# Start-up rework of the gated cross-attention and FFN block: split first-group loads, PE warm-up matmuls, early activation table load, first-group keys and values reordered

A Trainium2 kernel in Tile, reviewed for correctness before it was run.

## The reference

~~~python
import numpy as np
import jax
import jax.numpy as jnp
def _softmax(x, axis=-1):
    return jax.nn.softmax(x, axis=axis)
def _gelu(x):
    return jax.nn.gelu(x, approximate=True)
def _silu(x):
    return jax.nn.silu(x)
def _sigmoid(x):
    return jax.nn.sigmoid(x)
def _layernorm(x, axis=-1, eps=1e-05):
    m = jnp.mean(x, axis=axis, keepdims=True)
    v = jnp.var(x, axis=axis, keepdims=True)
    return (x - m) / jnp.sqrt(v + eps)
def _scatter_add(tgt, idx, src, axis=0):
    return tgt.at[idx].add(src)
def _segment_sum(src, seg, n):
    return jax.ops.segment_sum(src, seg, n)
kernel_name = 'mk_flamingo_gated_d1_seqx_r8_e848cc'
def setup_inputs(seed: int=0):
    np.random.seed(seed)
    _w = jnp.asarray
    def _rec_inputs():
        import jax
        import jax.numpy as jnp
        _rk = jax.random.key(seed)
        x = 4.136e-05 + 0.9999 * jax.random.normal(jax.random.fold_in(_rk, 1), (32, 128, 128), jnp.float32)
        _lenS = 128 - jax.random.randint(jax.random.fold_in(_rk, 7), (32,), 0, max(1, 128 // 4) + 1, jnp.int32)
        _lenS2 = 128 - jax.random.randint(jax.random.fold_in(_rk, 8), (32,), 0, max(1, 128 // 4) + 1, jnp.int32)
        _ctx_2048P = jax.random.normal(jax.random.fold_in(_rk, 11), (32, 16, 256), jnp.float32)
        _ctx_2048c = jax.random.dirichlet(jax.random.fold_in(_rk, 511), 0.3 * jnp.ones((16,), jnp.float32), (32, 128))
        _ctx_2048t = jnp.einsum('bsk,bkd->bsd', _ctx_2048c, _ctx_2048P)
        _ctx_2048t = _ctx_2048t * jax.lax.rsqrt(jnp.mean(jnp.square(_ctx_2048t)) + 1e-12) * 0.953939
        ctx_2048 = -0.000392918 + 0.999932 * (_ctx_2048t + 0.3 * jax.random.normal(jax.random.fold_in(_rk, 611), (32, 128, 256), jnp.float32))
        itok_Bx1_68_817 = jax.random.randint(jax.random.fold_in(_rk, 12), (32, 1), 68, 818, jnp.int32)
        _g = jax.random.normal(jax.random.fold_in(_rk, 9001), (2, 1), jnp.float32)
        _g = jnp.sign(_g) * jnp.maximum(jnp.abs(_g), 1.0) + (_g == 0) * 1.0
        g_xattn = _g[0]
        g_ffn = _g[1]
        return (x, ctx_2048, itok_Bx1_68_817, g_xattn, g_ffn)
    x, ctx_2048, itok_Bx1_68_817, g_xattn, g_ffn = _rec_inputs()
    def _L0_xattn_setup():
        import jax, jax.numpy as jnp
        import numpy as np
        UNITS = 128
        NUM_HEADS = 16
        MASK_VALUE = -1000000000000.0
        def _split_heads(x, n):
            B, S, D = x.shape
            return x.reshape(B, S, n, D // n).transpose(0, 2, 1, 3)
        key = jax.random.key(seed)
        k1, k2, k3, k4 = jax.random.split(key, 4)
        B, S = (8, 128)
        memory = jax.random.normal(k1, (B, S, 2 * UNITS), dtype=jnp.float32)
        query = jax.random.normal(k2, (B, S, UNITS), dtype=jnp.float32)
        b = jax.random.normal(k3, (S,), dtype=jnp.float32)
        seq_len = jax.random.randint(k4, (B, 1), 0, S, dtype=jnp.int32)
        return {'memory': memory, 'query': query, 'b': b, 'seq_len': seq_len}
    _L0_xattn_all = _L0_xattn_setup()
    _L0_xattn_in = {k: v for k, v in _L0_xattn_all.items() if k in ('b',)}
    del _L0_xattn_all
    def _L0_ffn_setup():
        import jax, jax.numpy as jnp
        import numpy as np
        B, S, D_MODEL, D_FF, E, R, TOP_K = (4, 256, 128, 512, 8, 16, 2)
        key = jax.random.key(seed)
        ks = jax.random.split(key, 9)
        sd = 1.0 / np.sqrt(D_MODEL)
        return {'hidden_states': jax.random.normal(ks[0], (B, S, D_MODEL), jnp.float32), 'wi': jax.random.normal(ks[1], (D_FF, D_MODEL), jnp.float32) * sd, 'bi': jax.random.normal(ks[2], (D_FF,), jnp.float32) * 0.01, 'wo': jax.random.normal(ks[3], (D_MODEL, D_FF), jnp.float32) * (1.0 / np.sqrt(D_FF)), 'bo': jax.random.normal(ks[4], (D_MODEL,), jnp.float32) * 0.01, 'lora_A': jax.random.normal(ks[5], (E, R, D_MODEL), jnp.float32) * sd, 'lora_B': jax.random.normal(ks[6], (E, D_FF, R), jnp.float32) * 0.02, 'gate_w': jax.random.normal(ks[7], (E, D_MODEL), jnp.float32) * sd, 'gate_b': jax.random.normal(ks[8], (E,), jnp.float32) * 0.01}
    _L0_ffn_all = _L0_ffn_setup()
    _L0_ffn_in = {k: v for k, v in _L0_ffn_all.items() if k in ('wi', 'bi', 'wo', 'bo', 'lora_A', 'lora_B', 'gate_w', 'gate_b')}
    del _L0_ffn_all
    return {'x': x, 'ctx_2048': ctx_2048, 'itok_Bx1_68_817': itok_Bx1_68_817, 'g_xattn': g_xattn, 'g_ffn': g_ffn, 'L0_xattn_b': _L0_xattn_in['b'], 'L0_ffn_wi': _L0_ffn_in['wi'], 'L0_ffn_bi': _L0_ffn_in['bi'], 'L0_ffn_wo': _L0_ffn_in['wo'], 'L0_ffn_bo': _L0_ffn_in['bo'], 'L0_ffn_lora_A': _L0_ffn_in['lora_A'], 'L0_ffn_lora_B': _L0_ffn_in['lora_B'], 'L0_ffn_gate_w': _L0_ffn_in['gate_w'], 'L0_ffn_gate_b': _L0_ffn_in['gate_b']}
def reference(x, ctx_2048, itok_Bx1_68_817, g_xattn, g_ffn, L0_xattn_b, L0_ffn_wi, L0_ffn_bi, L0_ffn_wo, L0_ffn_bo, L0_ffn_lora_A, L0_ffn_lora_B, L0_ffn_gate_w, L0_ffn_gate_b):
    import jax
    import jax.numpy as jnp
    def _L0_xattn_ref(memory, query, b, seq_len):
        import jax, jax.numpy as jnp
        import numpy as np
        UNITS = 128
        NUM_HEADS = 16
        MASK_VALUE = -1000000000000.0
        def _split_heads(x, n):
            B, S, D = x.shape
            return x.reshape(B, S, n, D // n).transpose(0, 2, 1, 3)
        B, S, _ = query.shape
        dh = UNITS // NUM_HEADS
        k_mem, v_mem = jnp.split(memory, 2, axis=2)
        Q = _split_heads(query, NUM_HEADS) * dh ** (-0.5)
        Kh = _split_heads(k_mem, NUM_HEADS)
        Vh = _split_heads(v_mem, NUM_HEADS)
        logits = jnp.einsum('bhqd,bhkd->bhqk', Q, Kh) + b
        valid = (jnp.arange(S)[None, :] < seq_len[:, 0:1]).astype(jnp.float32)
        logits = logits + MASK_VALUE * (1.0 - valid)[:, None, None, :]
        weights = jax.nn.softmax(logits, axis=-1)
        out = jnp.einsum('bhqk,bhkd->bhqd', weights, Vh)
        return out.transpose(0, 2, 1, 3).reshape(B, S, UNITS)
    def _L0_ffn_ref(hidden_states, wi, bi, wo, bo, lora_A, lora_B, gate_w, gate_b):
        import jax, jax.numpy as jnp
        import numpy as np
        B, S, D_MODEL, D_FF, E, R, TOP_K = (4, 256, 128, 512, 8, 16, 2)
        logits = jnp.einsum('bsd,ed->bse', hidden_states, gate_w) + gate_b
        scores = jax.nn.softmax(logits, axis=-1)
        top_v, top_i = jax.lax.top_k(scores, TOP_K)
        val_sum = top_v.sum(axis=-1)
        out = jnp.zeros_like(hidden_states)
        for e in range(E):
            count = (top_i == e).sum(axis=-1).astype(hidden_states.dtype)
            gate = count * val_sum
            inter = jnp.einsum('bsd,fd->bsf', hidden_states, wi) + bi + jnp.einsum('bsr,fr->bsf', jnp.einsum('bsd,rd->bsr', hidden_states, lora_A[e]), lora_B[e])
            h = jax.nn.relu(inter)
            expert_out = jnp.einsum('bsf,df->bsd', h, wo) + bo
            out = out + gate[..., None] * expert_out
        return out
    x = x + jnp.tanh(g_xattn[0]) * _L0_xattn_ref(ctx_2048, _layernorm(x, axis=-1), L0_xattn_b, itok_Bx1_68_817)
    x = x + jnp.tanh(g_ffn[0]) * _L0_ffn_ref(_layernorm(x, axis=-1), L0_ffn_wi, L0_ffn_bi, L0_ffn_wo, L0_ffn_bo, L0_ffn_lora_A, L0_ffn_lora_B, L0_ffn_gate_w, L0_ffn_gate_b)
    return x
_drawn_inputs = setup_inputs
def setup_inputs(seed=0):
    import zlib
    import numpy as np
    out = dict(_drawn_inputs(seed))
    spreads = {}
    factors = {'L0_ffn_bi': 8.0, 'L0_ffn_bo': 6.976, 'L0_ffn_gate_b': 8.0}
    for name, (base, spread) in spreads.items():
        noise = np.random.default_rng([zlib.crc32(name.encode()), seed]).standard_normal(out[name].shape)
        drawn = base * np.exp(spread * noise) if base else spread * noise
        out[name] = jnp.asarray(drawn.astype(out[name].dtype))
    for name, factor in factors.items():
        out[name] = (out[name] * factor).astype(out[name].dtype)
    return out
~~~

## The kernel before

This version passed the check below.

~~~python
from contextlib import ExitStack
import concourse.bass as bass
import concourse.tile as tile
from concourse import mybir
from concourse._compat import with_exitstack
from concourse.masks import make_identity
FP = mybir.dt.float32
I32 = mybir.dt.int32
AF = mybir.ActivationFunctionType
ALU = mybir.AluOpType
AX = mybir.AxisListType
P = 128
B, S, D = 32, 128, 128
H, DH = 16, 8
HS = 16
NS = 4
HB = 2
HH = NS * HB
GB = 4
NGRP = B // GB
E, R, DFF = 8, 16, 512
NFC = DFF // P
EPS = 1e-5
MASK_VALUE = -1.0e12
FP_MIN = 2.0**-126
PLAN = [
    [
        ("logits", 0), ("moments0",), ("relu", 2, 0), ("attend0", 0), ("bias", 2, 2), ("again",),
        ("second", 2, 0), ("turn",), ("bias", 2, 3), ("second", 2, 1), ("max", 0), ("common", 2, 2),
        ("sum", 2, 0), ("own", 2, 2), ("exp", 1),
    ],
    [
        ("logits", 1), ("attended",), ("queries", 0), ("common", 2, 3), ("turned",), ("sum", 2, 1),
        ("normalise",), ("relu", 2, 2), ("queries", 1), ("max", 1), ("result",), ("residual",),
        ("exp", 0), ("second", 2, 2), ("moments1",), ("keys",), ("group_values", -1),
        ("attend1", 1),
    ],
    [
        ("logits", 0), ("max", 0), ("own", 2, 3), ("exp", 1), ("attend0", 0), ("relu", 2, 3),
        ("again",), ("attended",), ("scale", 1), ("turn",), ("queries", 0), ("second", 2, 3),
        ("token", 1, 1), ("token", 1, 0), ("moments0",), ("sum", 2, 3), ("sum", 2, 2), ("turned",),
    ],
    [
        ("logits", 1), ("result",), ("queries", 1), ("out", 2, 0), ("token", 1, 2), ("token", 1, 3),
        ("max", 1), ("bias", 2, 1), ("result_out", 2, 0), ("tokens", 1), ("exp", 0), ("residual",),
        ("moments1",), ("attend1", 1), ("keys",), ("normalise",),
    ],
    [
        ("logits", 0), ("attend0", 0), ("tokens_sb", 1), ("max", 0), ("exp", 1), ("again",),
        ("turn",), ("moments0",), ("attended",), ("project", 1, 1), ("gates", 1, 1),
        ("project", 1, 0), ("gates", 1, 0), ("turned",), ("project_sb", 1, 1), ("normalise",),
        ("out", 2, 1), ("scores", 1), ("result_out", 2, 1), ("exps", 1), ("keys",), ("queries", 0),
        ("softmax", 1),
    ],
    [
        ("logits", 1), ("attend1", 1), ("max", 1), ("queries", 1), ("choice", 1, 0), ("result",),
        ("out", 2, 2), ("residual",), ("exp", 0), ("project_sb", 1, 0), ("moments1",),
        ("common", 1, 1), ("result_out", 2, 2),
    ],
    [
        ("logits", 0), ("max", 0), ("again",), ("exp", 1), ("masked", 1, 0), ("turn",),
        ("moments0",), ("turned",), ("choice", 1, 1), ("attend0", 0), ("features", 1, 0),
        ("features_sb", 1, 0), ("common", 1, 0), ("masked", 1, 1), ("keys",), ("attended",),
        ("queries", 0), ("own", 1, 0), ("group_keys", -2), ("result",),
    ],
    [
        ("logits", 1), ("normalise",), ("attend1", 1), ("features", 1, 1), ("residual",),
        ("moments1",), ("exp", 0), ("weight", 1), ("features_sb", 1, 1), ("own", 1, 1),
        ("relu", 1, 1), ("max", 1), ("bias", 1, 0), ("out", 2, 3), ("queries", 1),
        ("result_out", 2, 3),
    ],
]
END = [
    ("attend0", 0), ("bias", 2, 3), ("relu", 2, 0), ("attended",), ("result",), ("residual",),
    ("second", 2, 1), ("moments1",), ("second", 2, 0), ("common", 2, 2), ("scale", 1),
    ("own", 2, 2), ("token", 1, 1), ("sum", 2, 0), ("token", 1, 0), ("token", 1, 3), ("relu", 2, 2),
    ("common", 2, 3), ("token", 1, 2), ("own", 2, 3), ("sum", 2, 1), ("second", 2, 2),
    ("tokens", 1), ("relu", 2, 3), ("tokens_sb", 1), ("sum", 2, 2), ("second", 2, 3),
    ("project", 1, 1), ("sum", 2, 3), ("gates", 1, 1), ("project", 1, 0), ("bias", 2, 1),
    ("gates", 1, 0), ("common", 1, 1), ("out", 2, 0), ("project_sb", 1, 0), ("bias", 2, 2),
    ("scores", 1), ("exps", 1), ("softmax", 1), ("common", 1, 0), ("out", 2, 1),
    ("project_sb", 1, 1), ("choice", 1, 0), ("masked", 1, 0), ("choice", 1, 1),
    ("result_out", 2, 0), ("masked", 1, 1), ("common", 1, 3), ("weight", 1), ("bias", 1, 3),
    ("features", 1, 0), ("common", 1, 2), ("features_sb", 1, 0), ("own", 1, 0),
    ("result_out", 2, 1), ("features", 1, 1), ("bias", 1, 0), ("out", 2, 2), ("result_out", 2, 2),
    ("own", 1, 2), ("out", 2, 3), ("relu", 1, 2), ("relu", 1, 0), ("own", 1, 1),
    ("features_sb", 1, 1), ("own", 1, 3), ("relu", 1, 1), ("second", 1, 2), ("relu", 1, 3),
    ("second", 1, 0), ("second", 1, 1), ("sum", 1, 2), ("bias", 1, 2), ("sum", 1, 0),
    ("second", 1, 3), ("sum", 1, 1), ("result_out", 2, 3), ("sum", 1, 3), ("out", 1, 1),
    ("bias", 1, 1), ("out", 1, 0), ("result_out", 1, 0), ("out", 1, 2), ("result_out", 1, 1),
    ("out", 1, 3), ("result_out", 1, 2), ("result_out", 1, 3),
]
@with_exitstack
def gated_cross_block_kernel(
    ctx: ExitStack,
    tc: tile.TileContext,
    x: bass.AP,
    ctx_kv: bass.AP,
    seq_len: bass.AP,
    g_xattn: bass.AP,
    g_ffn: bass.AP,
    b_row: bass.AP,
    b_col: bass.AP,
    wi_t: bass.AP,
    bi_c: bass.AP,
    wo_t: bass.AP,
    bo: bass.AP,
    a_t: bass.AP,
    b_t: bass.AP,
    gate_t: bass.AP,
    gate_b: bass.AP,
    out: bass.AP,
):
    nc = tc.nc
    const = ctx.enter_context(tc.tile_pool(name="const", bufs=1))
    xin = ctx.enter_context(tc.tile_pool(name="xin", bufs=5))
    kin = ctx.enter_context(tc.tile_pool(name="kin", bufs=4))
    grp = ctx.enter_context(tc.tile_pool(name="grp", bufs=3))
    bat = ctx.enter_context(tc.tile_pool(name="bat", bufs=3))
    ep = ctx.enter_context(tc.tile_pool(name="ep", bufs=3))
    ffp = ctx.enter_context(tc.tile_pool(name="ffp", bufs=2))
    ps_lg = ctx.enter_context(tc.tile_pool(name="ps_lg", bufs=1, space=bass.MemoryType.PSUM))
    ps_lt = ctx.enter_context(tc.tile_pool(name="ps_lt", bufs=1, space=bass.MemoryType.PSUM))
    ps_av = ctx.enter_context(tc.tile_pool(name="ps_av", bufs=1, space=bass.MemoryType.PSUM))
    ps_sm = ctx.enter_context(tc.tile_pool(name="ps_sm", bufs=3, space=bass.MemoryType.PSUM))
    ctx.enter_context(tc.manual_schedule())
    shared = ps_av.tile([P, 2, 2, P], FP, name="shared")
    def small(shape, name):
        return ps_sm.tile(shape, FP, tag="sm", name=name)
    loaded = {}
    def load(g, keys=nc.sync):
        bs = slice(g * GB, (g + 1) * GB)
        xg = xin.tile([P, GB, D], FP, tag="xg", name=f"xg{g}")
        nc.sync.dma_start(out=xg, in_=x[bs].rearrange("b s d -> s b d"))
        kg = kin.tile([P, GB, D], FP, tag="kg", name=f"kg{g}")
        keys.dma_start(out=kg, in_=ctx_kv[bs, :, 0:D].rearrange("b s d -> s b d"))
        vg = kin.tile([P, GB, D], FP, tag="vg", name=f"vg{g}")
        nc.sync.dma_start(out=vg, in_=ctx_kv[bs, :, D : 2 * D].rearrange("b s d -> s b d"))
        loaded[g] = (xg, kg, vg)
    load(0, nc.scalar)
    len_i = const.tile([P, B], I32, name="len_i")
    nc.scalar.dma_start(out=len_i, in_=seq_len.to_broadcast([P, B]))
    b_key = const.tile([P, 1], FP, name="b_key")
    nc.scalar.dma_start(out=b_key, in_=b_col)
    gates = const.tile([P, 2], FP, name="gates")
    nc.scalar.dma_start(out=gates[:, 0:1], in_=g_xattn.to_broadcast([P, 1]))
    nc.scalar.dma_start(out=gates[:, 1:2], in_=g_ffn.to_broadcast([P, 1]))
    ident = const.tile([P, P], FP, name="ident")
    make_identity(nc, ident)
    nhalf = const.tile([P, GB], FP, name="nhalf")
    nc.vector.memset(nhalf, -0.5)
    kidx = const.tile([P, E], FP, name="kidx")
    nc.gpsimd.iota(kidx, [[1, E]], base=0, channel_multiplier=0, allow_small_or_imprecise_dtypes=True)
    pidx_i = const.tile([P, 1], I32, name="pidx_i")
    nc.gpsimd.iota(pidx_i, [[1, 1]], base=0, channel_multiplier=1)
    row_i = const.tile([P, 1], I32, name="row_i")
    nc.vector.tensor_scalar(row_i, pidx_i, 31, None, ALU.bitwise_and)
    row = const.tile([P, 1], FP, name="row")
    nc.vector.tensor_copy(row, row_i)
    pidx = const.tile([P, 1], FP, name="pidx")
    nc.vector.tensor_copy(pidx, pidx_i)
    head_mask = const.tile([P, HB], FP, name="head_mask")
    nc.vector.tensor_scalar(head_mask[:, 0:1], row, float(HS), None, ALU.is_lt)
    nc.vector.tensor_scalar(head_mask[:, 1:2], row, float(HS), None, ALU.is_ge)
    rev = const.tile([P, E], FP, name="rev")
    nc.vector.tensor_scalar(rev, kidx, -1.0, float(E), ALU.mult, ALU.add)
    qpads, kpads, values = [], [], []
    for i in range(2):
        kpads.append(const.tile([P, GB, H, HS], FP, name=f"kpad{i}"))
        qpads.append(const.tile([P, GB, H, HS], FP, name=f"qpad{i}"))
        values.append(const.tile([P, GB, H, 32], FP, name=f"values{i}"))
    def blank_keys(engine, i):
        engine.memset(kpads[i], 0.0)
        engine.memset(kpads[i].rearrange("p b h c -> p (b h) c")[:, :, DH], 1.0)
    def blank_queries(engine, i):
        engine.memset(qpads[i], 0.0)
        engine.memset(qpads[i].rearrange("p b h c -> p (b h) c")[:, :, DH + 1], 1.0)
    def blank_values(engine, i):
        engine.memset(values[i], 0.0)
        for odd in range(2):
            at = odd * (DH + 1) + DH
            engine.memset(
                values[i].rearrange("p b (h o) e -> p (b h) o e", o=2)[:, :, odd, at : at + 1], 1.0
            )
    blank_keys(nc.gpsimd, 0)
    blank_queries(nc.vector, 0)
    blank_values(nc.vector, 0)
    tg = const.tile([P, 2], FP, name="tg")
    nc.scalar.activation(tg, gates, AF.Tanh)
    len_f = const.tile([P, B], FP, name="len_f")
    some = const.tile([P, B], FP, name="some")
    bias_key = const.tile([P, B], FP, name="bias_key")
    load(1)
    wi_sb = const.tile([P, DFF], FP, name="wi_sb")
    nc.sync.dma_start(out=wi_sb, in_=wi_t)
    wo_sb = const.tile([P, NFC, D], FP, name="wo_sb")
    nc.sync.dma_start(out=wo_sb, in_=wo_t.rearrange("(c p) d -> p c d", p=P))
    ag_sb = const.tile([P, E * R + E], FP, name="ag_sb")
    nc.sync.dma_start(out=ag_sb[:, 0 : E * R], in_=a_t)
    nc.sync.dma_start(out=ag_sb[:, E * R :], in_=gate_t)
    bt_sb = const.tile([P, DFF], FP, name="bt_sb")
    nc.sync.dma_start(out=bt_sb, in_=b_t)
    gb_rep = const.tile([P, E], FP, name="gb_rep")
    nc.sync.dma_start(out=gb_rep, in_=gate_b.to_broadcast([P, E]))
    bi_sb = const.tile([P, NFC], FP, name="bi_sb")
    nc.sync.dma_start(out=bi_sb, in_=bi_c)
    nbi = const.tile([P, NFC], FP, name="nbi")
    bi_rep = const.tile([P, NFC, P], FP, name="bi_rep")
    bo2 = const.tile([P, D], FP, name="bo2")
    nc.sync.dma_start(out=bo2, in_=bo.to_broadcast([P, D]))
    load(2)
    def scale_and_shift(mv, times, flag, name):
        ve = grp.tile([P, GB], FP, tag="ve", name=f"ve_{name}")
        nc.gpsimd.tensor_scalar(ve, mv[:, :, 1], EPS, times, ALU.add, ALU.mult)
        nm = grp.tile([P, GB], FP, tag="nm", name=f"nm_{name}")
        nc.gpsimd.tensor_scalar(nm, mv[:, :, 0], -1.0, 1.0, ALU.mult, ALU.mult)
        rs = grp.tile([P, GB], FP, tag="rs_" + name[:2], name=f"rs_{name}")
        nc.gpsimd.tensor_tensor(rs, ve, nhalf, ALU.pow)
        if flag is not None:
            nc.gpsimd.tensor_tensor(rs, rs, flag, ALU.mult)
        sh = grp.tile([P, GB], FP, tag="sh_" + name[:2], name=f"sh_{name}")
        nc.gpsimd.tensor_tensor(sh, nm, rs, ALU.mult)
        return rs, sh
    def moments(src, mv, i, name):
        st = bat.tile([P, 6], FP, tag="st", name=f"st_{name}")
        nc.vector.bn_stats(st, src)
        nc.vector.bn_aggr(mv[:, i, :], st)
    group = {}
    batch = {}
    def query_moments(n):
        g, i = divmod(n, GB)
        if i == 0:
            xg, kg, vg = loaded[g]
            mv = grp.tile([P, GB, 2], FP, tag="mv1", name=f"mv1_{g}")
            group[g] = dict(xg=xg, kg=kg, vg=vg, mv=mv, q=qpads[g % 2], k=kpads[g % 2], v=values[g % 2])
        moments(group[g]["xg"][:, i, :], group[g]["mv"], i, f"a{n}")
    def lengths():
        nc.vector.tensor_copy(len_f, len_i)
        nc.vector.tensor_scalar(some, len_f, 0.0, None, ALU.is_gt)
        nc.vector.tensor_scalar(bias_key, len_f, pidx, MASK_VALUE, ALU.is_le, ALU.mult)
        nc.vector.tensor_scalar(bias_key, bias_key, b_key, None, ALU.add)
        nc.vector.tensor_tensor(bias_key, bias_key, some, ALU.mult)
    def group_keys(g):
        G = group[g]
        nc.gpsimd.tensor_copy(
            G["k"].rearrange("p b h c -> p (b h) c")[:, :, 0:DH],
            G["kg"].rearrange("p b (h e) -> p (b h) e", e=DH),
        )
        G["rs"], G["sh"] = scale_and_shift(
            G["mv"], float(DH), some[:, g * GB : (g + 1) * GB], f"q_{g}"
        )
        nc.gpsimd.tensor_copy(
            G["k"][:, :, :, DH + 1],
            bias_key[:, g * GB : (g + 1) * GB].unsqueeze(2).to_broadcast([P, GB, H]),
        )
        if g > 1:
            nc.gpsimd.memset(G["q"].rearrange("p b h c -> p (b h) c")[:, :, DH], 0.0)
    def group_values(g):
        G = group[g]
        v = G["v"].rearrange("p b (h o) e -> p (b h) (o e)", o=2)
        step = 32 + DH + 1
        for odd in range(2):
            nc.gpsimd.tensor_scalar(
                v[:, :, odd * step : odd * step + DH],
                G["vg"].rearrange("p b (h o e) -> p (b h) o e", o=2, e=DH)[:, :, odd, :],
                tg[:, 0:1], 1.0, ALU.mult, ALU.mult,
            )
        x1 = grp.tile([P, GB, D], FP, tag="x1", name=f"x1_{g}")
        mv2 = grp.tile([P, GB, 2], FP, tag="mv2", name=f"mv2_{g}")
        G.update(x1=x1, mv2=mv2)
    def normalise(n):
        g, i = divmod(n, GB)
        G = group[g]
        nc.scalar.activation(
            G["q"][:, i, :, 0:DH], G["xg"][:, i, :].rearrange("p (h e) -> p h e", e=DH),
            AF.Identity, scale=G["rs"][:, i : i + 1], bias=G["sh"][:, i : i + 1],
        )
    def half_of(t, i, c):
        return t[:, i, c * HH : (c + 1) * HH, :].rearrange("p h c -> p (h c)")
    def spread(engine, dst, src):
        engine.tensor_tensor(
            dst,
            src.unsqueeze(2).to_broadcast([P, 2, HB, P]),
            head_mask.unsqueeze(1).unsqueeze(3).to_broadcast([P, 2, HB, P]),
            ALU.mult,
        )
    def turn(n):
        g, i = divmod(n, GB)
        G = group[g]
        pt = small([P, 4, P], f"pt{n}")
        for s, t in enumerate((G["k"], G["q"])):
            for c in range(2):
                nc.tensor.transpose(pt[:, 2 * s + c, :], half_of(t, i, c), ident)
        batch[n] = dict(pt=pt)
    def turned(n):
        T = batch[n]
        kq = bat.tile([P, 4, P], FP, tag="kq", name=f"kq{n}", bufs=5)
        nc.scalar.copy(kq, T.pop("pt"))
        T["kq"] = kq
    def keys_by_head(n):
        ks = bat.tile([P, 2, HB, P], FP, tag="ks", name=f"ks{n}")
        spread(nc.gpsimd, ks, batch[n]["kq"][:, 0:2, :])
        batch[n]["ks"] = ks
    def by_strip(dst, lhs, rhs, half):
        return [
            [
                lambda r=slice(32 * s, 32 * s + 32), d=dst[:, s % 2, c], c=c: nc.tensor.matmul(
                    d, lhsT=lhs[r, c, :], rhs=rhs[r, c], start=True, stop=True
                )
                for c in range(2)
            ]
            for s in (2 * half, 2 * half + 1)
        ]
    def logits(n, half):
        T = batch[n]
        pool, tag = (ps_lt, "lt") if n < 2 and half == 1 else (ps_lg, "lg")
        lg = pool.tile([P, 2, 2, HB, S], FP, tag=tag, name=f"lg{n}_{half}")
        T["lg", half] = lg
        return by_strip(lg, T["kq"][:, 2:4, :], T["ks"], half)
    def maxima(n, half):
        g, i = divmod(n, GB)
        lg = batch[n].pop(("lg", half))
        nc.vector.tensor_reduce(
            group[g]["q"][:, i, :, DH].rearrange("p (c s j) -> p s c j", c=2, s=NS)[
                :, 2 * half : 2 * half + 2
            ],
            lg, AX.X, ALU.max, negate=True,
        )
    def turn_again(n):
        g, i = divmod(n, GB)
        for c in range(2):
            nc.tensor.transpose(shared[:, 1, c, :], half_of(group[g]["q"], i, c), ident)
    def queries_by_head(n, head):
        if head == 0:
            batch[n]["qs"] = bat.tile([P, 2, HB, P], FP, tag="qs", name=f"qs{n}")
            nc.scalar.mul(batch[n]["qs"][:, :, 0, :], shared[:, 1], head_mask[:, 0:1])
        else:
            nc.vector.tensor_scalar(
                batch[n]["qs"][:, :, 1, :], shared[:, 1], head_mask[:, 1:2], None, ALU.mult
            )
    def weights(n, half):
        T = batch[n]
        lt = ps_lt.tile([P, 2, 2, HB, P], FP, tag="lt", name=f"lt{n}_{half}")
        T["lt", half] = lt
        return by_strip(lt, T["kq"][:, 0:2, :], T["qs"], half)
    def products(t, half):
        strips = logits(t + 2, half) if inside(t + 2) else []
        strips += weights(t, 1 - half) if inside(t) else []
        for ms in zip(*strips):
            for m in ms:
                m()
    def exponentials(n, half):
        lt = batch[n].pop(("lt", half))
        e = ep.tile([P, HH, P], FP, tag="e", name=f"e{n}_{half}")
        nc.scalar.activation(e, lt.rearrange("p s c j q -> p (s c j) q"), AF.Exp)
        batch[n]["e", half] = e
    def attend(n, half):
        g, i = divmod(n, GB)
        e = batch[n].pop(("e", half))
        for odd in range(2):
            for j in range(HH // 2):
                s, c = 2 * half + j // 2, j % 2
                nc.tensor.matmul(
                    shared[32 * j : 32 * j + 32, 0, half, :],
                    lhsT=group[g]["v"][:, i, HH * c + HB * s + odd, :], rhs=e[:, 2 * j + odd, :],
                    start=(odd == 0), stop=(odd == 1),
                )
    def attended(n):
        avs = bat.tile([P, 2, P], FP, tag="avs", name=f"avs{n}")
        nc.scalar.copy(avs, shared[:, 0])
        batch[n]["avs"] = avs
    def turn_result(n):
        avt = small([P, 4, P], f"avt{n}")
        for half in range(2):
            nc.tensor.transpose(
                avt[:, 0:2, 64 * half : 64 * half + 64].rearrange("p c (s e) -> p s c e", e=32),
                batch[n]["avs"][:, half, :], ident,
            )
        batch[n]["avt"] = avt
    def residual(n):
        g, i = divmod(n, GB)
        G = group[g]
        avt = batch.pop(n)["avt"]
        av = avt[:, 0:2, :].rearrange("p c (j e) -> p (c j) e", e=32)[:, :, 0 : 2 * DH + 2]
        av = av.rearrange("p h (o e) -> p h o e", o=2)
        rd = bat.tile([P, H // 2, 2], FP, tag="rd", name=f"rd{n}")
        nc.vector.reciprocal(rd, av[:, :, :, DH])
        at = avt[:, 2, :]
        nc.vector.tensor_tensor(
            at.rearrange("p (h o e) -> p h o e", o=2, e=DH),
            av[:, :, :, 0:DH], rd.unsqueeze(3).to_broadcast([P, H // 2, 2, DH]), ALU.mult,
        )
        nc.vector.tensor_tensor(G["x1"][:, i, :], at, G["xg"][:, i, :], ALU.add)
    def residual_moments(n):
        g, i = divmod(n, GB)
        moments(group[g]["x1"][:, i, :], group[g]["mv2"], i, f"b{n}")
    def output_bias():
        nc.scalar.mul(nbi, bi_sb, -1.0)
        nc.scalar.copy(bi_rep, bi_sb.unsqueeze(2).to_broadcast([P, NFC, P]))
        pb = small([P, D], "pb")
        for c in range(NFC):
            nc.tensor.matmul(
                pb, lhsT=bi_rep[:, c, :], rhs=wo_sb[:, c, :], start=(c == 0), stop=(c == NFC - 1)
            )
        nc.vector.scalar_tensor_tensor(bo2, bo2, 2.0, pb, ALU.mult, ALU.add)
    def ffn_scale(g):
        G = group[g]
        G["rs2"], G["sh2"] = scale_and_shift(G["mv2"], 1.0, None, f"f_{g}")
        G["x2"] = ffp.tile([P, GB, D], FP, tag="x2", name=f"x2_{g}")
    def ffn_token(g, i):
        G = group[g]
        nc.scalar.activation(
            G["x2"][:, i, :], G["x1"][:, i, :], AF.Identity,
            scale=G["rs2"][:, i : i + 1], bias=G["sh2"][:, i : i + 1],
        )
    def ffn_turn(g):
        G = group[g]
        G["px"] = small([P, GB, P], f"px{g}")
        for i in range(GB):
            nc.tensor.transpose(G["px"][:, i, :], G["x2"][:, i, :], ident)
    def ffn_turned(g):
        G = group[g]
        G["xt"] = ffp.tile([P, GB, P], FP, tag="xt", name=f"xt{g}")
        nc.scalar.copy(G["xt"], G.pop("px"))
        G["z"] = ffp.tile([P, GB, E * R], FP, tag="z", name=f"z{g}")
        G["sc"] = grp.tile([P, GB, E], FP, tag="sc", name=f"sc_{g}")
    def ffn_project(g, part):
        G = group[g]
        pz = small([P, 2, E * R + E], f"pz{g}_{part}")
        for k in range(2):
            nc.tensor.matmul(
                pz[:, k, :], lhsT=G["xt"][:, 2 * part + k, :], rhs=ag_sb, start=True, stop=True
            )
        G["pz", part] = pz
    def ffn_gate_logits(g, part):
        G = group[g]
        nc.vector.tensor_tensor(
            G["sc"][:, 2 * part : 2 * part + 2, :], G["pz", part][:, :, E * R :],
            gb_rep.unsqueeze(1).to_broadcast([P, 2, E]), ALU.add,
        )
    def ffn_projected(g, part):
        G = group[g]
        nc.scalar.copy(G["z"][:, 2 * part : 2 * part + 2, :], G["pz", part][:, :, 0 : E * R])
    def over_e(t):
        return t.unsqueeze(2).to_broadcast([P, GB, E])
    def wide(tag, g):
        return grp.tile([P, GB, E], FP, tag=tag, name=f"{tag}_{g}")
    def thin(tag, g):
        return grp.tile([P, GB], FP, tag=tag, name=f"{tag}_{g}")
    def ffn_scores(g):
        sc = group[g]["sc"]
        mx = thin("mx", g)
        nc.vector.tensor_reduce(mx, sc, AX.X, ALU.max)
        nc.vector.tensor_tensor(sc, sc, over_e(mx), ALU.subtract)
    def ffn_exp(g):
        nc.scalar.activation(group[g]["sc"], group[g]["sc"], AF.Exp)
    def ffn_softmax(g):
        sc = group[g]["sc"]
        sm = thin("sm", g)
        nc.vector.tensor_reduce(sm, sc, AX.X, ALU.add)
        nc.vector.reciprocal(sm, sm)
        nc.vector.tensor_tensor(sc, sc, over_e(sm), ALU.mult)
        nc.vector.scalar_tensor_tensor(sc, sc, FP_MIN, sc, ALU.is_ge, ALU.mult)
    def ffn_choice(g, k):
        G = group[g]
        sc = G["sc"]
        v, c, hot = thin(f"v{k}", g), thin(f"c{k}", g), wide(f"hot{k}", g)
        nc.vector.tensor_reduce(v, sc, AX.X, ALU.max)
        nc.vector.tensor_tensor(hot, sc, over_e(v), ALU.is_equal)
        nc.vector.tensor_tensor(hot, hot, rev.unsqueeze(1).to_broadcast([P, GB, E]), ALU.mult)
        nc.vector.tensor_reduce(c, hot, AX.X, ALU.max)
        nc.vector.tensor_tensor(hot, hot, over_e(c), ALU.is_equal)
        G[f"v{k}"], G[f"hot{k}"] = v, hot
        if k == 0:
            nc.vector.scalar_tensor_tensor(sc, hot, -2.0, sc, ALU.mult, ALU.add)
        else:
            nc.vector.tensor_tensor(hot, hot, G["hot0"], ALU.subtract)
    def ffn_gate(g):
        G = group[g]
        w = thin("w", g)
        nc.gpsimd.tensor_tensor(w, G["v0"], G["v1"], ALU.add)
        nc.gpsimd.tensor_scalar(w, w, tg[:, 1:2], 1.0, ALU.mult, ALU.mult)
        G["w"] = w
    def ffn_bias(g, i):
        G = group[g]
        wb = bat.tile([P, D], FP, tag="wb", name=f"wb{g}_{i}")
        nc.gpsimd.tensor_scalar(wb, bo2, G["w"][:, i : i + 1], 1.0, ALU.mult, ALU.mult)
        nc.gpsimd.tensor_tensor(G["x1"][:, i, :], G["x1"][:, i, :], wb, ALU.add)
    def ffn_masked(g, k):
        G = group[g]
        zm = ffp.tile([P, GB, E * R], FP, tag=f"zm{k}", name=f"zm{g}_{k}")
        nc.gpsimd.tensor_tensor(
            zm.rearrange("p b (e r) -> p (b e) r", r=R),
            G["z"].rearrange("p b (e r) -> p (b e) r", r=R),
            G[f"hot{k}"].rearrange("p b e -> p (b e)").unsqueeze(2).to_broadcast([P, GB * E, R]),
            ALU.mult,
        )
        G["zm", k] = zm
    def ffn_features(g, k):
        G = group[g]
        pzt = small([P, GB, P], f"pzt{g}_{k}")
        for i in range(GB):
            nc.tensor.transpose(pzt[:, i, :], G["zm", k][:, i, :], ident)
        G["pzt", k] = pzt
    def ffn_featured(g, k):
        G = group[g]
        G["zt", k] = ffp.tile([P, GB, P], FP, tag=f"zt{k}", name=f"zt{g}_{k}")
        nc.scalar.copy(G["zt", k], G.pop(("pzt", k)))
        if k == 0:
            G["h"] = ffp.tile([P, NFC, GB * P], FP, tag="h", name=f"h{g}")
    def hidden(ph, weights, c, rows, **flags):
        nc.tensor.matmul(
            ph, lhsT=weights[:, c * P : (c + 1) * P], rhs=rows.rearrange("p b t -> p (b t)"), **flags
        )
    def ffn_common(g, c):
        if g < NGRP - 1:
            ph = small([P, GB * P], f"ph{g}_{c}")
        elif c == 0:
            ph = ps_lg.tile([P, 2, GB * P], FP, tag="lg", name=f"ph{g}_lg")
            group[g]["ph", 3] = ph[:, 1, :]
            ph = ph[:, 0, :]
        elif c == 1:
            ph = ps_lt.tile([P, 2, GB * P], FP, tag="lt", name=f"ph{g}_lt")[:, 0, :]
        elif c == 2:
            ph = shared.rearrange("p a c q -> p (a c q)")
        else:
            ph = group[g]["ph", 3]
        hidden(ph, wi_sb, c, group[g]["xt"], start=True, stop=False)
        group[g]["ph", c] = ph
    def ffn_own(g, c):
        G = group[g]
        hidden(G["ph", c], bt_sb, c, G["zt", 0], start=False, stop=True)
    def ffn_relu(g, c):
        G = group[g]
        r = ffp.tile([P, GB * P], FP, tag="r0", name=f"r{g}_{c}_0", bufs=4)
        nc.scalar.activation(r, G["ph", c], AF.Relu, bias=bi_sb[:, c : c + 1])
        G["r", c] = r
    def ffn_second(g, c):
        G = group[g]
        hidden(G["ph", c], bt_sb, c, G["zt", 1], start=False, stop=True, skip_group_check=True)
    def ffn_sum(g, c):
        G = group[g]
        nc.vector.scalar_tensor_tensor(
            G["h"][:, c, :], G.pop(("ph", c)), nbi[:, c : c + 1], G.pop(("r", c)), ALU.max, ALU.add
        )
    def ffn_out(g, i):
        G = group[g]
        po = small([P, D], f"po{g}_{i}")
        for c in range(NFC):
            nc.tensor.matmul(
                po, lhsT=G["h"][:, c, i * P : (i + 1) * P], rhs=wo_sb[:, c, :],
                start=(c == 0), stop=(c == NFC - 1),
            )
        G["po", i] = po
    def ffn_result(g, i):
        G = group[g]
        if i == 0:
            G["y"] = ffp.tile([P, GB, D], FP, tag="y", name=f"y{g}")
        nc.vector.scalar_tensor_tensor(
            G["y"][:, i, :], G.pop(("po", i)), G["w"][:, i : i + 1], G["x1"][:, i, :],
            ALU.mult, ALU.add,
        )
        if g == NGRP - 1:
            nc.sync.dma_start(out=out[g * GB + i], in_=G["y"][:, i, :])
        elif i == GB - 1:
            nc.sync.dma_start(out=out[g * GB : (g + 1) * GB].rearrange("b s d -> s b d"), in_=G["y"])
    def inside(n):
        return 0 <= n < B
    batch_steps = dict(
        logits=(products, None), exp=(exponentials, 0), max=(maxima, 2), attend0=(attend, -1),
        attend1=(attend, 0), attended=(attended, -1), normalise=(normalise, 4), turn=(turn, 3),
        turned=(turned, 3), keys=(keys_by_head, 3), again=(turn_again, 1),
        queries=(queries_by_head, 1), result=(turn_result, -1), residual=(residual, -1),
        moments1=(residual_moments, -1), moments0=(query_moments, 2 * GB),
    )
    group_steps = dict(
        group_keys=group_keys, group_values=group_values, scale=ffn_scale, token=ffn_token,
        tokens=ffn_turn, tokens_sb=ffn_turned, project=ffn_project, gates=ffn_gate_logits,
        project_sb=ffn_projected, scores=ffn_scores, exps=ffn_exp, softmax=ffn_softmax,
        choice=ffn_choice, masked=ffn_masked, weight=ffn_gate, bias=ffn_bias,
        features=ffn_features, features_sb=ffn_featured, common=ffn_common, own=ffn_own,
        relu=ffn_relu, second=ffn_second, sum=ffn_sum, out=ffn_out, result_out=ffn_result,
    )
    def step(t, name, *args):
        if name in batch_steps:
            do, ahead = batch_steps[name]
            if ahead is None:
                do(t, *args)
            elif inside(t + ahead):
                do(t + ahead, *args)
        else:
            back, *args = args
            g = t // GB - back
            if 0 <= g < NGRP:
                group_steps[name](g, *args)
    for i in range(GB):
        query_moments(i)
    lengths()
    group_keys(0)
    blank_queries(nc.vector, 1)
    blank_keys(nc.vector, 1)
    for t in range(-GB, B):
        r = t % GB
        if r == 0 and 3 <= t // GB + 3 < NGRP:
            load(t // GB + 3)
        for half in range(2):
            for what in PLAN[2 * r + half]:
                step(t, *what)
        if t == -1:
            blank_values(nc.gpsimd, 1)
        if t == 3:
            output_bias()
    for what in END:
        step(B, *what)
def kernel(**inputs):
    import numpy as _np
    import concourse.bacc as _bacc
    import concourse.tile as _tile
    from concourse import mybir as _mybir
    from concourse.bass_utils import run_bass_kernel_spmd as _run
    a = {k: _np.asarray(v) for k, v in inputs.items()}
    ins = {
        "x": a["x"],
        "ctx": a["ctx_2048"],
        "seq_len": a["itok_Bx1_68_817"].reshape(1, B),
        "g_xattn": a["g_xattn"].reshape(1, 1),
        "g_ffn": a["g_ffn"].reshape(1, 1),
        "b_row": a["L0_xattn_b"].reshape(1, S),
        "b_col": a["L0_xattn_b"].reshape(S, 1),
        "wi_t": a["L0_ffn_wi"].T,
        "bi_c": a["L0_ffn_bi"].reshape(NFC, P).T,
        "wo_t": a["L0_ffn_wo"].T,
        "bo": a["L0_ffn_bo"].reshape(1, D),
        "a_t": a["L0_ffn_lora_A"].reshape(E * R, D).T,
        "b_t": a["L0_ffn_lora_B"].transpose(0, 2, 1).reshape(E * R, DFF),
        "gate_t": a["L0_ffn_gate_w"].T,
        "gate_b": a["L0_ffn_gate_b"].reshape(1, E),
    }
    nc = _bacc.Bacc("TRN2", target_bir_lowering=False, num_devices=1)
    arrays, args = {}, []
    for name, v in ins.items():
        v = _np.ascontiguousarray(v)
        arrays[f"in_{name}_dram"] = v
        args.append(nc.dram_tensor(f"in_{name}_dram", v.shape, _mybir.dt.from_np(v.dtype), kind="ExternalInput").ap())
    args.append(nc.dram_tensor("out_0_dram", (B, S, D), FP, kind="ExternalOutput").ap())
    with _tile.TileContext(nc) as tc:
        gated_cross_block_kernel(tc, *args)
    r = _run(nc, [arrays], core_ids=[0])
    return r.results[0]["out_0_dram"]
~~~

## The change

The change shortens the time before the first batch can be processed. Batch 0 of the first group is loaded, normalised and keyed ahead of the other three, and eighteen dummy matmuls keep the PE busy while data arrives. A throwaway Tanh brings in the activation table before the gates have landed. The real gate Tanh, the clearing of the first value buffer and the first group's value preparation move later, off the critical start.

~~~diff
--- before.py
+++ after.py
@@ -14,8 +14,9 @@
 H, DH = 16, 8
 HS = 16
 NS = 4
 HB = 2
+NIDLE = 18
 HH = NS * HB
 GB = 4
 NGRP = B // GB
 E, R, DFF = 8, 16, 512
@@ -127,29 +128,43 @@
     shared = ps_av.tile([P, 2, 2, P], FP, name="shared")
     def small(shape, name):
         return ps_sm.tile(shape, FP, tag="sm", name=name)
     loaded = {}
-    def load(g, keys=nc.sync):
-        bs = slice(g * GB, (g + 1) * GB)
-        xg = xin.tile([P, GB, D], FP, tag="xg", name=f"xg{g}")
-        nc.sync.dma_start(out=xg, in_=x[bs].rearrange("b s d -> s b d"))
-        kg = kin.tile([P, GB, D], FP, tag="kg", name=f"kg{g}")
-        keys.dma_start(out=kg, in_=ctx_kv[bs, :, 0:D].rearrange("b s d -> s b d"))
-        vg = kin.tile([P, GB, D], FP, tag="vg", name=f"vg{g}")
-        nc.sync.dma_start(out=vg, in_=ctx_kv[bs, :, D : 2 * D].rearrange("b s d -> s b d"))
-        loaded[g] = (xg, kg, vg)
-    load(0, nc.scalar)
+    def load(g, first=None):
+        if first is not False:
+            xg = xin.tile([P, GB, D], FP, tag="xg", name=f"xg{g}")
+            kg = kin.tile([P, GB, D], FP, tag="kg", name=f"kg{g}")
+            vg = kin.tile([P, GB, D], FP, tag="vg", name=f"vg{g}")
+            loaded[g] = (xg, kg, vg)
+        xg, kg, vg = loaded[g]
+        part = {None: slice(0, GB), True: slice(0, 1), False: slice(1, GB)}[first]
+        bs = slice(g * GB + part.start, g * GB + part.stop)
+        nc.sync.dma_start(out=xg[:, part, :], in_=x[bs].rearrange("b s d -> s b d"))
+        keys = nc.scalar if first is False else nc.sync
+        keys.dma_start(out=kg[:, part, :], in_=ctx_kv[bs, :, 0:D].rearrange("b s d -> s b d"))
+        if first is not True:
+            bs = slice(g * GB, (g + 1) * GB)
+            nc.sync.dma_start(out=vg, in_=ctx_kv[bs, :, D : 2 * D].rearrange("b s d -> s b d"))
     len_i = const.tile([P, B], I32, name="len_i")
     nc.scalar.dma_start(out=len_i, in_=seq_len.to_broadcast([P, B]))
     b_key = const.tile([P, 1], FP, name="b_key")
     nc.scalar.dma_start(out=b_key, in_=b_col)
+    load(0, True)
+    load(0, False)
     gates = const.tile([P, 2], FP, name="gates")
     nc.scalar.dma_start(out=gates[:, 0:1], in_=g_xattn.to_broadcast([P, 1]))
     nc.scalar.dma_start(out=gates[:, 1:2], in_=g_ffn.to_broadcast([P, 1]))
+    idle = const.tile([P, P], FP, name="idle")
+    nc.vector.memset(idle, 0.0)
     ident = const.tile([P, P], FP, name="ident")
     make_identity(nc, ident)
     nhalf = const.tile([P, GB], FP, name="nhalf")
     nc.vector.memset(nhalf, -0.5)
+    busy = small([P, P], "busy")
+    for _ in range(NIDLE):
+        nc.tensor.matmul(busy, lhsT=idle, rhs=idle, start=True, stop=True)
+    tg = const.tile([P, 2], FP, name="tg")
+    nc.scalar.activation(tg, nhalf[:, 0:2], AF.Tanh)
     kidx = const.tile([P, E], FP, name="kidx")
     nc.gpsimd.iota(kidx, [[1, E]], base=0, channel_multiplier=0, allow_small_or_imprecise_dtypes=True)
     pidx_i = const.tile([P, 1], I32, name="pidx_i")
     nc.gpsimd.iota(pidx_i, [[1, 1]], base=0, channel_multiplier=1)
@@ -183,11 +198,8 @@
                 values[i].rearrange("p b (h o) e -> p (b h) o e", o=2)[:, :, odd, at : at + 1], 1.0
             )
     blank_keys(nc.gpsimd, 0)
     blank_queries(nc.vector, 0)
-    blank_values(nc.vector, 0)
-    tg = const.tile([P, 2], FP, name="tg")
-    nc.scalar.activation(tg, gates, AF.Tanh)
     len_f = const.tile([P, B], FP, name="len_f")
     some = const.tile([P, B], FP, name="some")
     bias_key = const.tile([P, B], FP, name="bias_key")
     load(1)
@@ -208,20 +220,22 @@
     bi_rep = const.tile([P, NFC, P], FP, name="bi_rep")
     bo2 = const.tile([P, D], FP, name="bo2")
     nc.sync.dma_start(out=bo2, in_=bo.to_broadcast([P, D]))
     load(2)
-    def scale_and_shift(mv, times, flag, name):
-        ve = grp.tile([P, GB], FP, tag="ve", name=f"ve_{name}")
-        nc.gpsimd.tensor_scalar(ve, mv[:, :, 1], EPS, times, ALU.add, ALU.mult)
-        nm = grp.tile([P, GB], FP, tag="nm", name=f"nm_{name}")
-        nc.gpsimd.tensor_scalar(nm, mv[:, :, 0], -1.0, 1.0, ALU.mult, ALU.mult)
-        rs = grp.tile([P, GB], FP, tag="rs_" + name[:2], name=f"rs_{name}")
-        nc.gpsimd.tensor_tensor(rs, ve, nhalf, ALU.pow)
+    def scale_and_shift(mv, times, flag, name, p=slice(0, GB), made=None):
+        made = {} if made is None else made
+        if p.start == 0:
+            for t in ("ve", "nm", "rs", "sh"):
+                tag = t if t in ("ve", "nm") else f"{t}_{name[:2]}"
+                made[t] = grp.tile([P, GB], FP, tag=tag, name=f"{t}_{name}")
+        ve, nm, rs, sh = (made[t][:, p] for t in ("ve", "nm", "rs", "sh"))
+        nc.gpsimd.tensor_scalar(ve, mv[:, p, 1], EPS, times, ALU.add, ALU.mult)
+        nc.gpsimd.tensor_scalar(nm, mv[:, p, 0], -1.0, 1.0, ALU.mult, ALU.mult)
+        nc.gpsimd.tensor_tensor(rs, ve, nhalf[:, p], ALU.pow)
         if flag is not None:
-            nc.gpsimd.tensor_tensor(rs, rs, flag, ALU.mult)
-        sh = grp.tile([P, GB], FP, tag="sh_" + name[:2], name=f"sh_{name}")
+            nc.gpsimd.tensor_tensor(rs, rs, flag[:, p], ALU.mult)
         nc.gpsimd.tensor_tensor(sh, nm, rs, ALU.mult)
-        return rs, sh
+        return made["rs"], made["sh"]
     def moments(src, mv, i, name):
         st = bat.tile([P, 6], FP, tag="st", name=f"st_{name}")
         nc.vector.bn_stats(st, src)
         nc.vector.bn_aggr(mv[:, i, :], st)
@@ -241,19 +255,20 @@
         nc.vector.tensor_scalar(bias_key, bias_key, b_key, None, ALU.add)
         nc.vector.tensor_tensor(bias_key, bias_key, some, ALU.mult)
     def group_keys(g):
         G = group[g]
-        nc.gpsimd.tensor_copy(
-            G["k"].rearrange("p b h c -> p (b h) c")[:, :, 0:DH],
-            G["kg"].rearrange("p b (h e) -> p (b h) e", e=DH),
-        )
-        G["rs"], G["sh"] = scale_and_shift(
-            G["mv"], float(DH), some[:, g * GB : (g + 1) * GB], f"q_{g}"
-        )
-        nc.gpsimd.tensor_copy(
-            G["k"][:, :, :, DH + 1],
-            bias_key[:, g * GB : (g + 1) * GB].unsqueeze(2).to_broadcast([P, GB, H]),
-        )
+        parts = (slice(0, 1), slice(1, GB)) if g == 0 else (slice(0, GB),)
+        for p in parts:
+            nc.gpsimd.tensor_copy(
+                G["k"][:, p].rearrange("p b h c -> p (b h) c")[:, :, 0:DH],
+                G["kg"][:, p].rearrange("p b (h e) -> p (b h) e", e=DH),
+            )
+            n = slice(g * GB + p.start, g * GB + p.stop)
+            nc.gpsimd.tensor_copy(
+                G["k"][:, p, :, DH + 1],
+                bias_key[:, n].unsqueeze(2).to_broadcast([P, p.stop - p.start, H]),
+            )
+            scale_and_shift(G["mv"], float(DH), some[:, g * GB : (g + 1) * GB], f"q_{g}", p, G)
         if g > 1:
             nc.gpsimd.memset(G["q"].rearrange("p b h c -> p (b h) c")[:, :, DH], 0.0)
     def group_values(g):
         G = group[g]
@@ -563,8 +578,11 @@
         if g == NGRP - 1:
             nc.sync.dma_start(out=out[g * GB + i], in_=G["y"][:, i, :])
         elif i == GB - 1:
             nc.sync.dma_start(out=out[g * GB : (g + 1) * GB].rearrange("b s d -> s b d"), in_=G["y"])
+    def later_values(g):
+        if g > 0:
+            group_values(g)
     def inside(n):
         return 0 <= n < B
     batch_steps = dict(
         logits=(products, None), exp=(exponentials, 0), max=(maxima, 2), attend0=(attend, -1),
@@ -573,9 +591,9 @@
         queries=(queries_by_head, 1), result=(turn_result, -1), residual=(residual, -1),
         moments1=(residual_moments, -1), moments0=(query_moments, 2 * GB),
     )
     group_steps = dict(
-        group_keys=group_keys, group_values=group_values, scale=ffn_scale, token=ffn_token,
+        group_keys=group_keys, group_values=later_values, scale=ffn_scale, token=ffn_token,
         tokens=ffn_turn, tokens_sb=ffn_turned, project=ffn_project, gates=ffn_gate_logits,
         project_sb=ffn_projected, scores=ffn_scores, exps=ffn_exp, softmax=ffn_softmax,
         choice=ffn_choice, masked=ffn_masked, weight=ffn_gate, bias=ffn_bias,
         features=ffn_features, features_sb=ffn_featured, common=ffn_common, own=ffn_own,
@@ -592,12 +610,14 @@
             back, *args = args
             g = t // GB - back
             if 0 <= g < NGRP:
                 group_steps[name](g, *args)
-    for i in range(GB):
+    query_moments(0)
+    lengths()
+    for i in range(1, GB):
         query_moments(i)
-    lengths()
     group_keys(0)
+    blank_values(nc.vector, 0)
     blank_queries(nc.vector, 1)
     blank_keys(nc.vector, 1)
     for t in range(-GB, B):
         r = t % GB
@@ -605,8 +625,11 @@
             load(t // GB + 3)
         for half in range(2):
             for what in PLAN[2 * r + half]:
                 step(t, *what)
+        if t == -3:
+            nc.scalar.activation(tg, gates, AF.Tanh)
+            group_values(0)
         if t == -1:
             blank_values(nc.gpsimd, 1)
         if t == 3:
             output_bias()
~~~

## The check

The check is the build for the chip, then a run in the instruction-level simulator with its race detector on. The run must end, and the outputs must be finite and agree with the reference within bounds. The ways it can end:

A. it passes
B. a data race: two accesses to the same memory (SBUF, PSUM or DRAM) that nothing orders, a PSUM bank conflict among them
C. a semaphore race: a wait that different increments can meet, or an increment or clear that is not ordered with a wait and can change what the wait sees
D. deadlock or hang: instructions wait on each other for ever, whether the build finds the cycle, the simulator stops, or the run times out
E. NaN or inf turns up in an output or on the way
F. wrong values: finite, but they differ from the reference by more than the check allows
G. a read of memory that was never written or still holds another tile's data, or an access out of bounds
H. the build refuses the kernel: no space, an operand or instruction that the hardware rules do not allow, or a check of the builder such as low-precision accumulation
I. the chip stops the program with an error

## The review, before the run

**Gate `tg` (first suspicion).** It is now written twice. The first write is `nc.scalar.activation(tg, nhalf[:, 0:2], AF.Tanh)`, a dummy value. The real one is `nc.scalar.activation(tg, gates, AF.Tanh)` at the end of t = -3. Any read between the two would give finite wrong values.

- The readers are `group_values` and `ffn_gate`. In the plan, `("group_values", -1)` gives g = t//4 + 1, so t = -4 yields g = 0.
- `later_values` drops that call, and `group_values(0)` follows the real Tanh at t = -3.
- The next call is g = 1 at t = 0. `ffn_gate` first runs for g = 0 at t = 7. No reader sees the dummy.
- The dummy's input `nhalf` is memset earlier on VectorE, so nothing unwritten is read.

**Value buffer 0.** `blank_values(nc.vector, 0)` now sits after `group_keys(0)`, still ahead of `group_values(0)` in program order. Tile therefore orders the Pool writes after the memsets. The first reader is `attend1` at t = 0. `x1` and `mv2`, made in `group_values(0)`, are first used by `residual(0)` and `moments1` at t = 1. `values[1]` is blanked at t = -1 and filled at t = 0, as before.

**Split loads.** `load(0, True)` makes all three tiles and fills batch 0 of `xg` and `kg`. `load(0, False)` fetches the tiles from `loaded[0]`, writes batches 1 to 3, and writes all of `vg`. Together they cover 0:1 and 1:4, with no gap or overlap. With `first=None`, the slice is 0:4 for all three tiles on the sync queue, as before. `load(4)` at t = 4 reuses the `kg0` and `vg0` slots; their last readers are `group_keys(0)` and `group_values(0)` at t = -3. `xg0` is last read at t = 4 and its slot is needed at t = 8.

**`scale_and_shift` in parts.** For g = 0 the parts are 0:1 and 1:4. Tiles are created only when `p.start == 0` and kept in `G`, so the second part writes the remaining columns of the same four tiles. `normalise` reads `G["rs"]` and `G["sh"]`, which `made=G` stores. The keys `ve`, `nm`, `rs` and `sh` collide with nothing in `G`. `ffn_scale` passes no `made`, gets a fresh dict and uses the returned pair. Tags come out identical (`rs_q_`, `sh_f_`).

**Shapes in `group_keys`.** `G["k"][:, p]` merges b and h: the b stride is 256 = 16×16. For `kg`, it is 128 = 16×8. Both merges are legal for 1 or 3 batches. The bias broadcast uses `p.stop - p.start`, matching `bias_key[:, n]`. All four moments are emitted before `group_keys(0)`, and `lengths()` also precedes it.

**PSUM.** `busy` takes one `sm` slot of three; the pools still use 1 + 2 + 2 + 3 = 8 banks. Every matmul has `start=True, stop=True` and reads `idle`, which is memset. The tile has no reader after the last dummy matmul, so its slot frees early. Later tiles still share the three slots. Reuse starts with a PE write behind PE writes, and no later matmul accumulates onto what `busy` left.

**Deadlock.** PE's dummy matmuls wait only on VectorE's `idle` memset, which waits on nothing. Pool waits on VectorE's moments and lengths; VectorE waits on DMAs and the early Pool iotas. The ACT queue issues its DMAs before the dummy Tanh. No cycle appears.

**Space and numerics.** `idle` adds 512 bytes per partition to roughly 170 KiB, inside the about 208 KiB of usable SBUF that the Trainium skill's page "SBUF — State Buffer" gives. The arithmetic per element is the same as before; only order and grouping differ.

**Least trusted place:** the partial writes and reads of `xg`, `kg`, `mv`, `ve` and `rs` for group 0, which rely on dependency tracking for slices of one tile. The earlier version already relied on that for `mv[:, i, :]` and `gates[:, 0:1]`.

Chances: A 93%, B 1.5%, C 0.5%, D 1.5%, E 0.5%, F 1%, G 1%, H 1%, I 0%.

Forecast: A

## The result

The version passed the check. It also gave the right result on a Trainium2 chip.

## An earlier try

An earlier version of this change gave wrong values:

~~~text
output 0 (32, 128, 128): relative error 2.215e-01 (under 2e-2 is asked for); farthest at (3, 33, 61): -4.707061767578125 for -0.5084699392318726
~~~

From that version to this one:

~~~diff
--- before.py
+++ after.py
@@ -221,19 +221,20 @@
     bo2 = const.tile([P, D], FP, name="bo2")
     nc.sync.dma_start(out=bo2, in_=bo.to_broadcast([P, D]))
     load(2)
-    def scale_and_shift(mv, times, flag, name, parts=(slice(0, GB),)):
-        ve = grp.tile([P, GB], FP, tag="ve", name=f"ve_{name}")
-        nm = grp.tile([P, GB], FP, tag="nm", name=f"nm_{name}")
-        rs = grp.tile([P, GB], FP, tag="rs_" + name[:2], name=f"rs_{name}")
-        sh = grp.tile([P, GB], FP, tag="sh_" + name[:2], name=f"sh_{name}")
-        for p in parts:
-            nc.gpsimd.tensor_scalar(ve[:, p], mv[:, p, 1], EPS, times, ALU.add, ALU.mult)
-            nc.gpsimd.tensor_scalar(nm[:, p], mv[:, p, 0], -1.0, 1.0, ALU.mult, ALU.mult)
-            nc.gpsimd.tensor_tensor(rs[:, p], ve[:, p], nhalf[:, p], ALU.pow)
-            if flag is not None:
-                nc.gpsimd.tensor_tensor(rs[:, p], rs[:, p], flag[:, p], ALU.mult)
-            nc.gpsimd.tensor_tensor(sh[:, p], nm[:, p], rs[:, p], ALU.mult)
-        return rs, sh
+    def scale_and_shift(mv, times, flag, name, p=slice(0, GB), made=None):
+        made = {} if made is None else made
+        if p.start == 0:
+            for t in ("ve", "nm", "rs", "sh"):
+                tag = t if t in ("ve", "nm") else f"{t}_{name[:2]}"
+                made[t] = grp.tile([P, GB], FP, tag=tag, name=f"{t}_{name}")
+        ve, nm, rs, sh = (made[t][:, p] for t in ("ve", "nm", "rs", "sh"))
+        nc.gpsimd.tensor_scalar(ve, mv[:, p, 1], EPS, times, ALU.add, ALU.mult)
+        nc.gpsimd.tensor_scalar(nm, mv[:, p, 0], -1.0, 1.0, ALU.mult, ALU.mult)
+        nc.gpsimd.tensor_tensor(rs, ve, nhalf[:, p], ALU.pow)
+        if flag is not None:
+            nc.gpsimd.tensor_tensor(rs, rs, flag[:, p], ALU.mult)
+        nc.gpsimd.tensor_tensor(sh, nm, rs, ALU.mult)
+        return made["rs"], made["sh"]
     def moments(src, mv, i, name):
         st = bat.tile([P, 6], FP, tag="st", name=f"st_{name}")
         nc.vector.bn_stats(st, src)
@@ -261,13 +262,12 @@
                 G["k"][:, p].rearrange("p b h c -> p (b h) c")[:, :, 0:DH],
                 G["kg"][:, p].rearrange("p b (h e) -> p (b h) e", e=DH),
             )
-        G["rs"], G["sh"] = scale_and_shift(
-            G["mv"], float(DH), some[:, g * GB : (g + 1) * GB], f"q_{g}", parts
-        )
-        nc.gpsimd.tensor_copy(
-            G["k"][:, :, :, DH + 1],
-            bias_key[:, g * GB : (g + 1) * GB].unsqueeze(2).to_broadcast([P, GB, H]),
-        )
+            n = slice(g * GB + p.start, g * GB + p.stop)
+            nc.gpsimd.tensor_copy(
+                G["k"][:, p, :, DH + 1],
+                bias_key[:, n].unsqueeze(2).to_broadcast([P, p.stop - p.start, H]),
+            )
+            scale_and_shift(G["mv"], float(DH), some[:, g * GB : (g + 1) * GB], f"q_{g}", p, G)
         if g > 1:
             nc.gpsimd.memset(G["q"].rearrange("p b h c -> p (b h) c")[:, :, DH], 0.0)
     def group_values(g):
@@ -579,6 +579,9 @@
             nc.sync.dma_start(out=out[g * GB + i], in_=G["y"][:, i, :])
         elif i == GB - 1:
             nc.sync.dma_start(out=out[g * GB : (g + 1) * GB].rearrange("b s d -> s b d"), in_=G["y"])
+    def later_values(g):
+        if g > 0:
+            group_values(g)
     def inside(n):
         return 0 <= n < B
     batch_steps = dict(
@@ -589,7 +592,7 @@
         moments1=(residual_moments, -1), moments0=(query_moments, 2 * GB),
     )
     group_steps = dict(
-        group_keys=group_keys, group_values=group_values, scale=ffn_scale, token=ffn_token,
+        group_keys=group_keys, group_values=later_values, scale=ffn_scale, token=ffn_token,
         tokens=ffn_turn, tokens_sb=ffn_turned, project=ffn_project, gates=ffn_gate_logits,
         project_sb=ffn_projected, scores=ffn_scores, exps=ffn_exp, softmax=ffn_softmax,
         choice=ffn_choice, masked=ffn_masked, weight=ffn_gate, bias=ffn_bias,
@@ -625,6 +628,7 @@
                 step(t, *what)
         if t == -3:
             nc.scalar.activation(tg, gates, AF.Tanh)
+            group_values(0)
         if t == -1:
             blank_values(nc.gpsimd, 1)
         if t == 3:
~~~

## Which parts matter

Each of these was run through the same check:

- the change without its part at lines 152 to 189 (from `kidx = const.tile([P, E], FP, name="kidx")`) of the kernel before: passed the check

## Why

**The gate scalar `tg`.** This is the riskiest place, and the earlier try shows the slip. `tg` is first written by `nc.scalar.activation(tg, nhalf[:, 0:2], AF.Tanh)`, which puts tanh(-0.5), about -0.46, in both columns. The real value comes from `nc.scalar.activation(tg, gates, AF.Tanh)`, which stands in the loop after both plan halves of t = -3.

`group_values` multiplies the values by `tg[:, 0:1]`. The plan holds `("group_values", -1)` in `PLAN[1]`, so at t = -4 it would act on g = -4 // 4 + 1 = 0. That is one trip before the real write. Tile orders accesses as the code writes them, so such a read takes the dummy, correctly synchronised and wrong.

The earlier try already had the dummy and the late Tanh; both are unchanged in the diff between the tries. It still mapped `group_values=group_values` and had no call after the Tanh. Its output was finite with relative error 2.215e-01, farthest at (3, 33, 61). Index 3 is the last batch of group 0, the only group reached early, since g = 1 runs at t = 0. The reference's |gate| is at least 1, so its |tanh| is at least 0.76 and the dummy cannot match it.

The passing version adds `if g > 0:` in `later_values` and places `group_values(0)` directly after the real Tanh. `ffn_gate`, the reader of `tg[:, 1:2]`, first runs at t = 7, so the FFN gate was right in both tries.

The same diff also moves the `bias_key` copy into the part loop and rearranges `scale_and_shift`. By reading, both forms write the same columns with the same values. No run separates these edits from the move of `group_values(0)`; the arithmetic singles out the move.

**Value buffer 0.** `blank_values(nc.vector, 0)` now follows `group_keys(0)` but still precedes the loop, so it comes before `group_values(0)`. The first reader is `attend1` at t = 0. A blank placed after `group_values(0)` would have zeroed the values (not run).

**Split tiles of group 0.** `if first is not False:` makes `xg`, `kg` and `vg` once, and `if p.start == 0:` makes `ve`, `nm`, `rs` and `sh` once. The slices 0:1 and 1:4 then fill the same tiles, except `vg`, which one DMA fills whole. Passing `G` as `made` stores `rs` and `sh` where `normalise` looks for them. Without the `p.start` test, the second part would make a new `rs` whose column 0 nothing writes, and `normalise(0)` would read it (not run).

**Warm-up.** `busy` takes one of three `sm` slots. Every one of the 18 matmuls has `start=True, stop=True` and reads the zeroed `idle`. Later PSUM users begin with their own start or a transpose, so nothing adds onto `busy`.

**The run with a part left out.** The part at lines 152 to 189 covers the warm-up matmuls, the dummy Tanh, and the removal of the early `blank_values(nc.vector, 0)` and early real Tanh. Without it, `tg` holds the real value from the start, buffer 0 is blanked twice, and the check passes. So the split loads, split keys and late `group_values(0)` stand without the dummy. That run has no dummy to misread, so it does not test the `tg` order.

No timing is shown, so whether the start became faster is not settled.

## On a chip

The chip run reported gave the right result for its inputs. What these runs leave open is the gain: whether 18 matmuls of zeros bring the PE to its full clock in time. The Trainium skill's page "TensorE: Matmul & The Clock Gate" ties that clock to about 3.4 µs of activity in a free-running window, and no timing is shown.

## The review in hindsight

The forecast was right. The deciding step was the first suspicion: `tg` "is now written twice", so any read between the two writes "would give finite wrong values". The review then computed that `("group_values", -1)` at t = -4 yields g = 0 and found that `later_values` drops that call. It also placed the FFN gate's first read at t = 7. The earlier try failed with finite wrong values, farthest off in batch 3, as that hazard predicts when the filter is missing.

The named least trusted place, partial writes of group 0's tiles, was not where the earlier try broke. That ranking was reasonable for the version under review, because the `tg` order had already been closed by counting trips.

## What to carry to other kernels

When a change first fills a buffer with a throwaway value and moves the real write later, list every reader and count the loop trip of its first read, plan offsets included. Automatic dependency tracking follows the order of the code, so an early reader gets the placeholder with no race to report and, where the placeholder is finite as here, the output can be finite and wrong. An error whose farthest point lies in the first group is a hint to check such start-up reads.
